# A change to a kernel

A Trainium2 kernel in raw Bass. Each change is traced through the code before it is run; then its result is given, and at the end why.

## The inputs

From the reference program:

~~~python
kernel_name = 'mk_conv_attn_hybrid_d2_conv_nchw512_r4_dbc99f'
~~~

The reference program's inputs, by name, type and shape:

~~~text
x: float32 [16, 128, 28, 28]
L0_conv_dw_w: float32 [128, 1, 3, 3]
L0_conv_dw_b: float32 [128]
L0_conv_bn1_g: float32 [128]
L0_conv_bn1_b: float32 [128]
L0_conv_bn1_m: float32 [128]
L0_conv_bn1_v: float32 [128]
L0_conv_pw_w: float32 [128, 128, 1, 1]
L0_conv_pw_b: float32 [128]
L0_conv_bn2_g: float32 [128]
L0_conv_bn2_b: float32 [128]
L0_conv_bn2_m: float32 [128]
L0_conv_bn2_v: float32 [128]
L1_attn_Wq: float32 [128, 128]
L1_attn_Wk: float32 [128, 128]
L1_attn_Wv: float32 [128, 128]
L1_ffn_Wr: float32 [128, 8]
L1_ffn_W1: float32 [8, 128, 512]
L1_ffn_b1: float32 [8, 512]
L1_ffn_W2: float32 [8, 512, 128]
L1_ffn_b2: float32 [8, 128]
~~~

## The kernel

This version passes the check below. Parts that the changes do not touch are left out, as marked.

~~~python
from contextlib import ExitStack
import concourse.bass as bass
from concourse import mybir
F32 = mybir.dt.float32
F16 = mybir.dt.float16
BF16 = mybir.dt.bfloat16
I32 = mybir.dt.int32
U32 = mybir.dt.uint32
ALU = mybir.AluOpType
ACT = mybir.ActivationFunctionType
AX = mybir.AxisListType
P = 128
IMAGES, SIDE = 16, 28
L = SIDE * SIDE
HALF = L // 2
TOKENS = IMAGES * L
TT, NT = 112, 7
PAD = SIDE + 2
TAPS = 9
PARTS, GROUP_CHANNELS = 4, 32
PLANE = PAD * PAD
EPS = 1e-5
BELOW_QK = 0.25 - 2.0 ** -26
GROUP = 4
DW_THRESH, PW_THRESH = 4.0, 0.001
V_THRESH = 0.3
E, HID = 8, 512
FC = HID // P
WSCALE = 64.0
TILE = 256
REGION = TOKENS + TILE
# ... lines 32 to 34 left out
ROW = 2 * P + 6
SKIP = 1.0e6
MAXT = TOKENS // TILE + 1
BANK = 512
# ... lines 39 to 46 left out
SUM_DEEP, SUM_AHEAD = 4, 2
STORE_BATCHES = 4
TAKE = 16
STORE_DEEP = STORE_BATCHES * DEEP
HELD_AT = (0, 12)
# ... lines 52 to 66 stand in the diff
def build(nc, a, out):
    xs16 = nc.dram_tensor("dispatched_rows", (XROWS, ROW), F16, kind="Internal").ap()
    xs = xs16.bitcast(U32)
    ys = nc.dram_tensor("expert_rows", (2 * TOKENS, P), F32, kind="Internal").ap()
    planes = nc.dram_tensor("conv_planes", (2, 2, P, PLANE), F16, kind="Internal").ap()
    x_img = a["x"].rearrange("b c h w -> b c (h w)")
    out_img = out.rearrange("b c h w -> b c (h w)")
    with ExitStack() as ctx:
        def sb(name, shape, dt):
            return ctx.enter_context(nc.sbuf_tensor(name, shape, dt))
        def sem(name):
            return ctx.enter_context(nc.semaphore(name))
        psum = [ctx.enter_context(nc.psum_tensor(f"pair_{n}", [P, 2 * BANK], F32)) for n in "abcd"]
        pa, pb, pc, pd = psum
        ident = sb("ident", [P, P], F32)
# ... lines 82 to 87 stand in the diff
        chan = sb("chan", [P, 10], F32)
        dw_w = sb("dw_w", [P, PARTS, TAPS], F32)
        dw64 = sb("dw64", [P, PARTS, TAPS], F32)
        dw16 = sb("dw16", [P, PARTS, TAPS], F16)
        same = sb("same", [P, GROUP_CHANNELS], F32)
        bn = sb("bn", [P, 2, 8], F32)
        wr = sb("wr", [P, E], F32)
        wr_c = sb("wr_c", [P, E], F32)
        avg_all = sb("avg_all", [P, P], F32)
# ... lines 97 to 103 left out
        xb = xb_x1[:, 0:2 * L].rearrange("p (u l) -> p u l", u=2)
# ... lines 105 to 107 left out
        plane = conv_y[:, 0:PLANE].bitcast(F16).rearrange("p (n c) -> p n c", n=2)
# ... lines 109 to 117 left out
        st = sb("st", [TT, 2 * NT * 6], F32)
        ln = sb("ln", [TT, 5, 2 * NT], F32)
        var = sb("var", [P, NORMS], F32)
# ... lines 121 to 140 left out
        staged = t2_all[:, IMAGES * L - 2 * E * HID:IMAGES * L].rearrange("p (n e h) -> p n e h", n=2, e=E)
# ... lines 142 to 145 left out
        w_raw = part(4 * P).rearrange("p (n c) -> p n c", n=4)
# ... lines 147 to 149 left out
        base = sb("base", [P, E], F32)
# ... lines 151 to 167 left out
        pad_rows = sb("pad_rows", [P, 2, ROW], F16)
# ... lines 169 to 180 left out
        fetched = p1_area[0:TT, :].rearrange("p (u t k d) -> p u t k d", u=FETCHED, t=NT, k=2)
        later = w1_place[0:TT, 0:(ROW_BUFFERS - FETCHED) * 2 * NT * P].rearrange("p (u t k d) -> p u t k d", u=ROW_BUFFERS - FETCHED, t=NT, k=2)
# ... lines 183 to 189 stand in the diff
            "stats1_ready", "stats2_ready", "var_ready", "root_ready", "norm_ready",
            "t1_ready", "xn1_ready", "xnt_ready", "xt_ready",
            "q_ready", "k_ready", "v_ready", "sq_ready", "sk_ready", "sv_ready",
            "score_ready", "seen_ready", "tri_ready", "att_ready", "t2_ready", "t2_kept_0", "t2_kept_1",
            "t2t_ready", "logit_read", "xn2_ready", "hi_ready", "lo_ready", "chosen_ready", "rank_ready", "rank_read",
            "rows_ready", "sent_0", "sent_1", "gates", "stage_loaded", "w_mean", "w_centred", "b1_loaded", "w_hi_ready", "w_lo_ready",
# ... lines 196 to 207 left out
        def some(value):
            return not (isinstance(value, int) and value <= 0)
# ... lines 210 to 222 left out
        def steps(eng, body, end=STEPS):
            for k in range(LOOP_FROM):
                body(Step(k, k // 2, k % 2))
            with eng.Fori(LOOP_FROM // 2, LOOP_TO // 2) as j:
                body(Step(2 * j, j, 0))
# ... lines 228 to 235 stand in the diff
            return nc.values_load_multi_w_load_instructions(
                entries[0:1, bass.ds(t, count)], engines=[engine], min_val=0, max_val=most,
# ... lines 238 to 242 left out
        def score_pair(t):
            return pa if t in (0, 2, 4) else pc
        @block.sync
# ... lines 246 to 273 stand in the diff
            def stack_high(i, j, u):
                if some(64 * j):
                    gate(f"stacked_{u}", 64 * j)
                if some(i - 1):
                    gate("conv_ready", i - 1)
                gate("xhi_ready", i + 1)
                sp.dma_start(planes[u, 0], plane[:, 0, :]).then_inc(S["high_out"], 16)
            def stack_low(i, u):
# ... lines 282 to 285 left out
                sp.dma_start(planes[u, 1], plane[:, 1, :]).then_inc(S["plane_out"], 16)
# ... lines 287 to 289 left out
            def stack_part(s, u):
                sp.dma_start(stacked[s * GROUP_CHANNELS:(s + 1) * GROUP_CHANNELS, u, :, :],
# ... lines 292 to 308 stand in the diff
                if step.image(0):
                    i, _, u = step.image(0)
                    stack_low(i, u)
                if step.image(0) and (not isinstance(step.k, int) or step.k + 2 < IMAGES):
# ... lines 313 to 318 stand in the diff
            sp.dma_start(b2[1:2, :], b2_tmp[:, 1, :]).then_inc(S["b2_moved"], 16)
            tiles_at = {}
            def take_rows(t):
                count = min(DEEP, TILES - t)
                tiles_at.update(zip(range(t, t + count), table(mybir.EngineType.SP, tile_row, t, count, XROWS - TILE)))
            def load_tile(t):
# ... lines 325 to 328 left out
                sp.dma_start_transpose(xrt[:, slot, :, :], xs16[bass.ds(tiles_at[t], TILE), 0:2 * P]).then_inc(S[f"xrt_loaded_{slot}"], 16)
                if slot == 0 and some(q - 1):
                    sp.wait_ge(S["dest_ready"], q - 1)
                sp.dma_start(fld[:, half, slot, :, :], xs16[bass.ds(tiles_at[t], TILE), 2 * P:ROW].bitcast(F32).rearrange("(s p) c -> p s c", p=P)).then_inc(S[f"fields_{half}"], 16)
# ... lines 333 to 371 left out
        def _(pool):
            G = nc.gpsimd
            done = [0]
            def const(ins):
                done[0] += 1
# ... lines 377 to 412 stand in the diff
            const(G.iota(tcount[:], [[0, E], [TILE, MAXT]], base=0, channel_multiplier=0, allow_small_or_imprecise_dtypes=True))
            settle()
            assert done[0] == POOL_CONSTS, done
            G.memset(pad_rows[:], 0.0).then_inc(S["pad_ready"], 1)
            pool.wait_ge(S["pad_ready"], 1)
            G.memset(pad_rows[:, :, 2 * P:2 * P + 2].bitcast(F32), SKIP).then_inc(S["pad_ready"], 1)
            pool.wait_ge(S["pad_ready"], 2)
            G.memset(pad_rows[:, :, 2 * P + 2:ROW].bitcast(F32), 0.0).then_inc(S["pad_ready"], 1)
# ... lines 421 to 440 left out
            def send_rows(u, t):
                for k in range(2):
                    pool.indirect_dma_start(
                        xs, bass.IndirectOffsetOnAxis(ap=pos[:, u, t, k:k + 1].bitcast(U32), axis=0),
                        rows[:, u, t, :].bitcast(U32), None, bounds_check=rows_end, oob_is_err=False).then_inc(S[f"sent_{u}"], 16)
# ... lines 446 to 459 left out
                        send_rows(i % 2, t - at - 1)
                store_tile(t)
# ... lines 462 to 486 stand in the diff
            def conv(step, i, j, u, first, end):
# ... lines 488 to 492 left out
                for tap in range(first, end):
                    ky, kx = tap // 3, tap % 3
                    for h in range(2):
                        for g in range(PARTS):
                            last = T.matmul(pa[g * GROUP_CHANNELS:(g + 1) * GROUP_CHANNELS, h * BANK:h * BANK + HALF], tap_w[:, g, tap, :],
                                            stacked_rows[:, u, g, ky + 14 * h:ky + 14 * h + 14, kx:kx + SIDE],
                                            start=(tap == 0), stop=(tap == TAPS - 1), tile_position=(0, g * GROUP_CHANNELS))
# ... lines 500 to 505 stand in the diff
                pe.wait_ge(S["h1_ready"], i + 1)
                for h in range(2):
# ... lines 508 to 515 stand in the diff
                for t in range(NT):
                    last = T.transpose(pb[0:TT, t * P:(t + 1) * P], x1[:, u, t * TT:(t + 1) * TT], ident[:])
                last.then_inc(S["t1_ready"], 1)
            def turn_xn(i):
                pe.wait_ge(S["xn1_ready"], i + 1)
                for t in range(NT):
                    last = T.transpose(pb[:, t * P:t * P + TT], xn[:, t, :], ident[0:TT, 0:TT])
                last.then_inc(S["xnt_ready"], 1)
            def project(pair, w, ready):
                for c0, c1 in ((0, BANK), (BANK, L)):
                    last = T.matmul(pair[:, c0:c1], w_t[:, w, :], xt[:, c0:c1], start=True, stop=True)
                last.then_inc(S[ready], 1)
# ... lines 528 to 536 left out
            def values(i):
# ... lines 538 to 540 left out
                for t in range(NT):
                    last = T.matmul(pc[0:TT, t * P:(t + 1) * P], xt[:, t * TT:(t + 1) * TT], w_t[:, 2, :], start=True, stop=True)
                last.then_inc(S["v_ready"], 1)
            def scores(step, i, ts):
                for t in ts:
# ... lines 546 to 549 left out
                    if t == 1:
                        pe.wait_ge(S["sv_ready"], i + 1)
                        if step.image(0):
                            pe.wait_ge(S["gvar_ready"], i + 4)
# ... lines 554 to 557 left out
                    for c0 in range(0, width, BANK):
                        c1 = min(c0 + BANK, width)
                        last = T.matmul(score_pair(t)[0:TT, c0:c1], sk[:, t * TT:(t + 1) * TT], sq[:, t * TT + c0:t * TT + c1], start=True, stop=True)
                    last.then_inc(S["score_ready"], 1)
            def attend(i):
                pe.wait_ge(S["tri_ready"], i + 1)
                pe.wait_ge(S["sv_ready"], i + 1)
                for h in range(2):
                    tiles = [t for t in range(NT) if t * TT < (h + 1) * HALF]
                    for t in tiles:
                        l0 = max(t * TT, h * HALF)
# ... lines 569 to 575 stand in the diff
                    T.transpose(pd[0:TT, t * P:(t + 1) * P], t2[:, u, t * TT:(t + 1) * TT], ident[:])
            def logits(u):
                for t in range(NT):
                    last = T.matmul(pd[0:TT, LOGITS + t * E:LOGITS + (t + 1) * E], t2[:, u, t * TT:(t + 1) * TT], wr_c[:], start=True, stop=True)
                last.then_inc(S["t2t_ready"], 1)
            def rank(i, pair):
                pe.wait_ge(S["chosen_ready"], i + 1)
                T.matmul(pair[:, 0:(NT + 1) * E], before[0:TT, :], chosen[:, :], start=True, stop=False)
                for t in range(NT):
                    n_after = NT - t
                    last = T.matmul(pair[:, (t + 1) * E:(NT + 1) * E].rearrange("p (t e) -> p t e", e=E), ones[0:TT, :],
                                    chosen[:, t * E:(t + 1) * E].rearrange("p (k e) -> p k e", k=1).broadcast_to([TT, n_after, E]),
                                    start=False, stop=(t == NT - 1))
# ... lines 589 to 600 stand in the diff
                if add:
# ... lines 602 to 627 left out
            def held_t2(i):
# ... lines 629 to 634 left out
                for t in range(NT):
                    last = T.matmul(pa[0:TT, LOGITS + t * E:LOGITS + (t + 1) * E], t2[:, i % 2, t * TT:(t + 1) * TT], wr_c[:], start=True, stop=True)
# ... lines 637 to 642 left out
            def hidden(t):
# ... lines 644 to 648 left out
                for f in range(FC):
                    for m, (wp, xp) in enumerate(((0, 0), (0, 1), (1, 0))):
                        last = T.matmul(hp[:, f * TILE:(f + 1) * TILE], w1[:, wp, bass.ds(w0 + f * P, P)],
# ... lines 652 to 654 left out
            def output(t):
# ... lines 656 to 659 left out
                for s in range(2):
# ... lines 661 to 663 left out
                    for f in range(FC):
                        for m, (wp, gp) in enumerate(((0, 0), (1, 0), (0, 1))):
                            last = T.matmul(dst, ghl[:, t % 2, gp, f * TILE + s * P:f * TILE + (s + 1) * P],
# ... lines 667 to 677 left out
            for t in range(TILES):
                for i in range(HELD, IMAGES):
                    if t == HELD_AT[i - HELD]:
                        held_t2(i)
                    if t == HELD_AT[i - HELD] + 8:
                        pe.wait_ge(S["xn2_ready"], i + 1)
# ... lines 684 to 689 left out
            def turn_sum(i):
# ... lines 691 to 693 left out
                for t in range(NT):
                    last = T.transpose(psum[i % SUM_DEEP][:, t * P:t * P + TT], ysum[:, i % SUM_DEEP, t, :], ident[0:TT, 0:TT])
                last.then_inc(S["yt_ready"], 1)
            for i in range(IMAGES):
                turn_sum(i)
        @block.scalar
# ... lines 700 to 713 stand in the diff
                A.activation(xn64[:, :], xb[:, u, :], ACT.Identity, scale=gs[:, 22:23], bias=shift[:, GN:GN + 1]).then_inc(S["xn_ready"], 1)
# ... lines 715 to 724 stand in the diff
                A.activation(h1[:, :].rearrange("p (h c) -> p h c", h=2), halves(pa), ACT.Relu,
                             scale=bn[:, 0, 2:3], bias=bn[:, 0, 7:8]).then_inc(S["h1_ready"], 1)
            def second_relu(i):
                if some(i):
                    act.wait_ge(S["x1_ready"], i)
                act.wait_ge(S["pw_ready"], i + 1)
                A.activation(h2[:, :].rearrange("p (h c) -> p h c", h=2), halves(pd), ACT.Relu,
                             scale=bn[:, 1, 6:7], bias=bn[:, 1, 7:8]).then_inc(S["h2_ready"], 1)
            def norm_rows(out_, pair, n0, ts, done, width=P):
                for t in ts:
                    last = A.activation(out_[:, t, 0:width], pair[0:TT, t * P:t * P + width], ACT.Identity,
                                        scale=rstd[0:TT, n0 + t:n0 + t + 1], bias=shift[0:TT, n0 + t:n0 + t + 1])
                if NT - 1 in ts:
                    last.then_inc(S[done], 1)
# ... lines 739 to 744 left out
            def see(i, ts):
                for t in ts:
# ... lines 747 to 750 left out
                    A.activation(seen[:, t * L + t * TT:(t + 1) * L], score_pair(t)[0:TT, 0:L - t * TT], ACT.Sign).then_inc(S["seen_ready"], 1)
            def over_threshold(out_, pair, i, ready, done):
                act.wait_ge(S[ready], i + 1)
                A.activation(out_, pair[:, 0:L], ACT.Relu, bias=below_qk[:, 0:1]).then_inc(S[done], 1)
            def high_rows(i, j, u):
                if some(16 * 2 * NT * j):
                    act.wait_ge(S[f"sent_{u}"], 16 * 2 * NT * j)
                act.wait_ge(S["xn2_ready"], i + 1)
                A.activation(rows[:, u, :, 0:P], xf[:, :, :], ACT.Identity).then_inc(S["hi_ready"], 1)
            def high_weights(j):
                act.wait_ge(S["w_centred"], j + 1)
                act.wait_ge(S["b1_loaded"], 16 * j + 16)
                A.activation(w1[:, 0, bass.ds(j * HID, HID)], staged[:, 0, j, :], ACT.Copy, scale=WSCALE).then_inc(S["w_hi_ready"], 1)
                A.activation(w2[:, 0, bass.ds(j * HID, HID)], staged[:, 1, j, :], ACT.Copy, scale=WSCALE).then_inc(S["w_hi_ready"], 1)
            def deviations(step):
                act.wait_ge(S["var_ready"], step.k + 1)
                A.activation(root[:, :], var[:, :], ACT.Sqrt).then_inc(S["root_ready"], 1)
            def body(step):
                norm, cnv, add, att, moe = (step.image(d) for d in range(5))
# ... lines 770 to 777 left out
                if add:
                    if some(add[0]):
                        act.wait_ge(S["xnt_ready"], add[0])
                    norm_rows(xn, pb, 0, range(NT), "xn1_ready")
# ... lines 782 to 787 stand in the diff
                    first_relu(cnv[0])
                if moe:
                    if some(moe[0]):
# ... lines 791 to 798 stand in the diff
                    over_threshold(sk[:, :], pa, add[0], "k_ready", "sk_ready")
                    over_threshold(sq[:, :], pb, add[0], "q_ready", "sq_ready")
# ... lines 801 to 804 left out
            def gelu(t):
# ... lines 806 to 808 left out
                for h in range(2):
                    act.wait_ge(S["h_ready"], 2 * t + h + 1)
                    A.activation(half_of(g, t, h), hp[:, h * BANK:(h + 1) * BANK], ACT.Gelu, scale=1.0 / WSCALE).then_inc(S["g_ready"], 1)
# ... lines 812 to 849 left out
        def _(dve):
            V = nc.vector
            class Chain:
                def __init__(self, name, base):
                    self.name, self.base, self.n = name, base, 0
                def __call__(self, ins, part=None, image=None):
                    ins.then_inc(S[self.name], 1)
                    self.n += 1
                    if part is not None:
                        group_sums(part, image)
                    dve.wait_ge(S[self.name], self.base + self.n)
# ... lines 861 to 864 left out
            def newton(link, v, r, t0, t1, out_):
                link(V.reciprocal(out_, r))
# ... lines 867 to 891 stand in the diff
                link(V.tensor_tensor(dw64[half:P, :, :], dw64[half:P, :, :], dw16[half:P, :, :], ALU.subtract))
                V.tensor_tensor(tap_w[:, :, :, :].rearrange("p g t c -> p (g t) c"), bc_mid(same[:, :], PARTS * TAPS),
                                bc_last(dw64[:, :, :].rearrange("p g t -> p (g t)"), GROUP_CHANNELS), ALU.mult).then_inc(S["taps_ready"], 1)
            def group_sums(part, image):
# ... lines 896 to 902 left out
                elif part == 1:
                    V.bn_stats(gst[:, 6:12], xb[:, u, HALF:L]).then_inc(S["dve_w"], 1)
# ... lines 905 to 922 left out
                V.tensor_scalar(gs[:, 16:17], pc[:, 0:1], -0.25, None, ALU.mult).then_inc(S["gvar_ready"], 1)
                dve.wait_ge(S["gvar_ready"], i + 1)
                V.scalar_tensor_tensor(out=var[:, GN:GN + 1], in0=gs[:, 14:15], scalar=gs[:, 16:17], in1=gs[:, 15:16], op0=ALU.mult, op1=ALU.add)
            def token_stats(pair, n0, done):
                for t in range(NT):
                    last = V.bn_stats(st[:, 6 * (n0 + t):6 * (n0 + t) + 6], pair[0:TT, t * P:(t + 1) * P])
# ... lines 929 to 1017 left out
            def place(link, i, u, pair):
                dve.wait_ge(S["rank_ready"], i + 1)
                link(V.tensor_tensor(rt3(7), pair[0:TT, 0:NT * E].rearrange("p (t e) -> p t e", e=E), bc_mid(base[0:TT, :], NT), ALU.add))
                V.tensor_tensor(base[:, :], base[:, :], pair[:, NT * E:(NT + 1) * E], ALU.add).then_inc(S["rank_read"], 1)
# ... lines 1022 to 1026 left out
                V.tensor_copy(pos[:, u, :, :].rearrange("p t k -> p k t"), rs[:, 10:12, :]).then_inc(S["rows_ready"], 1)
                assert link.n == DVE_STEPS["z"], link.n
# ... lines 1029 to 1037 stand in the diff
                    V.scalar_tensor_tensor(out=w[:, 1, bass.ds(j * HID, HID)], in0=staged[:, stage, j, :], scalar=WSCALE,
                                           in1=w[:, 0, bass.ds(j * HID, HID)], op0=ALU.mult, op1=ALU.subtract).then_inc(S["w_lo_ready"], 1)
            def body(step):
# ... lines 1041 to 1048 stand in the diff
                    dve.wait_ge(S["t2t_ready"], moe[0] + 1)
                    token_stats(pd, NT, "stats2_ready")
                if add:
                    dve.wait_ge(S["t1_ready"], add[0] + 1)
                    token_stats(pb, 0, "stats1_ready")
                if step.normed():
                    variances(norm_link, step)
                if moe:
                    take_logits(moe[0], pd)
# ... lines 1058 to 1064 stand in the diff
                    z_link = route(*moe, following, att)
                else:
# ... lines 1067 to 1072 left out
                if add:
                    spikes(sv[:, :], pc[0:TT, 0:NT * P], add[0], V_THRESH, "v_ready", "sv_ready")
# ... lines 1075 to 1084 stand in the diff
                    keep_early()
                if isinstance(step.k, int) and step.k == EARLY_IMAGES + 4:
                    early_tables()
            def counts(link, from_, shift_, compare, into):
                link(V.scalar_tensor_tensor(out=tsmall[:, 0, :], in0=descend[:, :], scalar=float(REGION), in1=from_, op0=ALU.mult, op1=ALU.add))
                link(V.tensor_scalar(tsmall[:, 1, :], tsmall[:, 0, :], -float(E * REGION + shift_), None, ALU.add))
# ... lines 1091 to 1124 left out
            def late_tables(part):
# ... lines 1126 to 1144 left out
                elif part == 5:
# ... lines 1146 to 1148 left out
                    V.tensor_copy(pad_at[:, :], base[:, :]).then_inc(S["tables_late"], 1)
                    dve.wait_ge(S["tables_late"], 1)
            def split_b2():
                V.tensor_scalar(b2_tmp[:, 0, :], b2_raw[:, :], WSCALE, None, ALU.mult).then_inc(S["b2_split"], 1)
                dve.wait_ge(S["b2_split"], 1)
                V.scalar_tensor_tensor(out=b2_tmp[:, 1, :], in0=b2_raw[:, :], scalar=WSCALE, in1=b2_tmp[:, 0, :],
# ... lines 1155 to 1160 stand in the diff
                first = q * DEEP
                place, uses = q % STORE_BATCHES, q // STORE_BATCHES
                if some(uses):
# ... lines 1164 to 1169 left out
                V.scalar_tensor_tensor(out=arg[:, half, 0:count, :], in0=mine[:, half, 0:count, :], scalar=0.5, in1=f[:, :, :, 2],
                                       op0=ALU.subtract, op1=ALU.mult).then_inc(S["arg_ready"], 1)
# ... lines 1172 to 1259 left out
~~~

## The check

Each version is built for the chip and then run in the instruction-level simulator with its race detector on. The run must end, and the outputs must be finite and agree with the reference within bounds. A version can fail by a data race, a semaphore race, a deadlock, NaN or inf, wrong values, a read of memory that it has not written, or a refusal by the build. The simulator fills memory that was never written with NaN and refuses most reads of bytes that still belong to an earlier tile.

## Change 1, to the kernel above

~~~diff
--- before.py
+++ after.py
@@ -52,15 +52,18 @@
 LATE_TABLES_AT = 26
 LATE_PARTS = 6
 PADS_AT = 44
-POOL_CONSTS = 31
-W_LOADS = 20
+POOL_CONSTS, FIRST_CONSTS = 31, 5
+W_LOADS = 16
 GELU_HALF = FC // 2
-WEIGHTS_FROM, WEIGHTS_TO = 1, E + 1
+WEIGHTS_AT = {2: (0, 1), 3: (2, 3), 4: (4, 5), 5: (6,), 6: (7,)}
+SPARE_AT = 3
 CHANNEL_PARAMETERS = ("dw_b", "pw_b", "bn1_g", "bn1_b", "bn1_m", "bn1_v", "bn2_g", "bn2_b", "bn2_m", "bn2_v")
 GN = 2 * NT
 LOGITS = NT * P
 NORMS = 2 * NT + 1
 STEPS = IMAGES + 3
+OVER_FIRST = (IMAGES * L - 2 * E * HID) // L
+assert max(WEIGHTS_AT) < OVER_FIRST + 3 < 10
 LOOP_FROM, LOOP_TO = 10, IMAGES - 2
 SUM_PARTS = 7
 DVE_STEPS = {"x": 4, "norm": 7, "z": 16}
@@ -82,6 +85,7 @@
         ident16 = sb("ident16", [P, P], F16)
         group_avg = sb("group_avg", [P, P], F32)
         before = sb("before", [P, P], BF16)
+        table_warm = sb("table_warm", [P, 1], F32)
         ones = sb("ones", [P, P], BF16)
         causal = sb("causal", [P, TT], BF16)
         w_t = sb("w_t", [P, 4, P], F32)
@@ -183,7 +187,7 @@
         ysum = w2_place[0:TT, 0:SUM_DEEP * NT * P].rearrange("p (u t d) -> p u t d", u=SUM_DEEP, t=NT)
         o = seen_g[:, 0:2 * SUM_DEEP * L].bitcast(F32).rearrange("p (u l) -> p u l", u=SUM_DEEP)
         S = {n: sem(n) for n in (
-            "w_loaded", "pool_const", "w_turned", "w_copied", "consts_ready", "bn_var", "bn_root",
+            "w_loaded", "dw_loaded", "pool_const", "w_turned", "w_copied", "consts_ready", "bn_var", "bn_root",
             "dve_taps", "taps_ready", "dve_set", "b2_split", "b2_moved",
             "x_loaded_0", "x_loaded_1", "again_0", "again_1", "gstat_ready", "gmean_ready", "gvar_ready", "xn_ready", "xhi_ready", "xlo_ready", "high_out", "plane_out", "stacked_0", "stacked_1", "tile_gate", "plane_gate", "conv_ready",
             "h1_ready", "pwm_ready", "pw_ready", "h2_ready", "x1_ready",
@@ -228,8 +232,8 @@
                 body(Step(2 * j + 1, j, 1))
             for k in range(LOOP_TO, end):
                 body(Step(k, k // 2, k % 2))
-        def with_weights(step):
-            return isinstance(step.k, int) and WEIGHTS_FROM <= step.k < WEIGHTS_TO
+        def weights_of(step):
+            return WEIGHTS_AT.get(step.k, ()) if isinstance(step.k, int) else ()
         def table(engine, entries, t, count, most):
             if isinstance(t, int):
                 count = min(count, TILES - t)
@@ -246,28 +250,27 @@
         def _(sp):
             sp.dma_start(xb[:, 0, :], x_img[0]).then_inc(S["x_loaded_0"], 16)
             with nc.allow_non_contiguous_dma(reason="small parameters"):
+                for s in range(PARTS):
+                    rows_of_part = slice(s * GROUP_CHANNELS, (s + 1) * GROUP_CHANNELS)
+                    sp.dma_start(dw_w[rows_of_part, :, :], a["L0_conv_dw_w"].rearrange("(g p) k h w -> p g (k h w)", p=GROUP_CHANNELS)).then_inc(S["dw_loaded"], 16)
+                sp.dma_start(xb[:, 1, :], x_img[1]).then_inc(S["x_loaded_1"], 16)
                 for n, name in enumerate(("L1_attn_Wq", "L1_attn_Wk", "L1_attn_Wv")):
                     sp.dma_start(w_raw[:, n, :], a[name]).then_inc(S["w_loaded"], 16)
                 sp.dma_start(w_raw[:, 3, :], a["L0_conv_pw_w"].rearrange("o c h w -> o (c h w)")).then_inc(S["w_loaded"], 16)
-                for s in range(PARTS):
-                    rows_of_part = slice(s * GROUP_CHANNELS, (s + 1) * GROUP_CHANNELS)
-                    sp.dma_start(dw_w[rows_of_part, :, :], a["L0_conv_dw_w"].rearrange("(g p) k h w -> p g (k h w)", p=GROUP_CHANNELS)).then_inc(S["w_loaded"], 16)
-                for n, name in list(enumerate(CHANNEL_PARAMETERS))[:5]:
-                    sp.dma_start(chan[:, n:n + 1], a["L0_conv_" + name].rearrange("(c k) -> c k", k=1)).then_inc(S["w_loaded"], 16)
                 sp.dma_start(wr[:, :], a["L1_ffn_Wr"]).then_inc(S["w_loaded"], 16)
                 sp.dma_start(b2_raw[:, :], a["L1_ffn_b2"].rearrange("(k e) d -> k (e d)", k=1)).then_inc(S["w_loaded"], 16)
-            sp.dma_start(xb[:, 1, :], x_img[1]).then_inc(S["x_loaded_1"], 16)
             sp.dma_start(x1[:, 0, :], x_img[0]).then_inc(S["again_0"], 16)
             sp.dma_start(x1[:, 1, :], x_img[1]).then_inc(S["again_1"], 16)
-            for e in range(E):
-                sp.dma_start(staged[:, 0, e, :], a["L1_ffn_W1"][e]).then_inc(S["stage_loaded"], 16)
-                sp.dma_start(staged[:, 1, e, :].rearrange("p (f d) -> p f d", f=FC),
-                             a["L1_ffn_W2"][e].rearrange("(f p) d -> p f d", p=P)).then_inc(S["stage_loaded"], 16)
-            sp.wait_ge(S["pad_ready"], 3)
+            def stage_weights(n):
+                sp.dma_start(staged[:, 0, n, :], a["L1_ffn_W1"][n]).then_inc(S["stage_loaded"], 16)
+                sp.dma_start(staged[:, 1, n, :].rearrange("p (f d) -> p f d", f=FC),
+                             a["L1_ffn_W2"][n].rearrange("(f p) d -> p f d", p=P)).then_inc(S["stage_loaded"], 16)
             spare = TILES - LEAST_TILES + 1
-            for n in range(spare):
-                r0 = E * REGION + n * TILE
-                sp.dma_start(xs[r0:r0 + TILE, :].rearrange("(s p) c -> p s c", p=P), pad_rows[:, :, :].bitcast(U32)).then_inc(S["padded"], 16)
+            def pad_spare_tiles():
+                sp.wait_ge(S["pad_ready"], 3)
+                for n in range(spare):
+                    r0 = E * REGION + n * TILE
+                    sp.dma_start(xs[r0:r0 + TILE, :].rearrange("(s p) c -> p s c", p=P), pad_rows[:, :, :].bitcast(U32)).then_inc(S["padded"], 16)
             def gate(name, value):
                 sp.wait_ge(S[name], value)
                 sp.sem_inc(S["plane_gate"], 1)
@@ -292,17 +295,16 @@
                              planes[u, s % 2].rearrange("(g p) x -> p g x", p=GROUP_CHANNELS)).then_inc(S[f"stacked_{u}"], 16)
             def body(step):
                 j = step.j
-                if with_weights(step):
-                    n = step.k - WEIGHTS_FROM
+                for n in weights_of(step):
                     sp.wait_ge(S["w_mean"], n + 1)
                     sp.dma_start(staged[P - 1:P, 0, n, :], a["L1_ffn_b1"][n:n + 1]).then_inc(S["b1_loaded"], 16)
-                    if n == E - 1:
-                        sp.wait_ge(S["w_lo_ready"], 2 * E)
                 if step.image(0):
                     stack_high(*step.image(0))
                 if step.image(3):
                     i, _, u = step.image(3)
                     sp.wait_ge(S["t2_ready"], i + 1)
+                    if isinstance(i, int) and i == OVER_FIRST:
+                        sp.wait_ge(S["w_lo_ready"], 2 * E)
                     sp.dma_start(t2_all[:, bass.ds(i * L, L)], t2[:, u, :]).then_inc(S[f"t2_kept_{u}"], 16)
                     if not isinstance(i, int) or i + 2 < IMAGES:
                         sp.dma_start(x1[:, u, :], x_img[bass.ds(i + 2, 1)].rearrange("a c l -> c (a l)")).then_inc(S[f"again_{u}"], 16)
@@ -313,6 +315,11 @@
                     i, _, u = step.image(0)
                     sp.wait_ge(S["xn_ready"], i + 1)
                     sp.dma_start(xb[:, u, :], x_img[bass.ds(i + 2, 1)].rearrange("a c l -> c (a l)")).then_inc(S[f"x_loaded_{u}"], 16)
+                if isinstance(step.k, int):
+                    for n in WEIGHTS_AT.get(step.k + 1, ()):
+                        stage_weights(n)
+                    if step.k == SPARE_AT:
+                        pad_spare_tiles()
             steps(sp, body, STEPS - 1)
             sp.wait_ge(S["b2_split"], 2)
             sp.dma_start(b2[0:1, :], b2_tmp[:, 0, :]).then_inc(S["b2_moved"], 16)
@@ -377,36 +384,39 @@
                 ins.then_inc(S["pool_const"], 1)
             def settle():
                 pool.wait_ge(S["pool_const"], done[0])
+            ga = group_avg[:].rearrange("p (g r) -> p g r", r=GROUP)
+            const(G.memset(group_avg[:], 1.0 / GROUP))
+            const(G.memset(st[:], 0.0))
+            const(G.memset(var[:], 1.0))
+            settle()
+            const(G.affine_select(out=ga, in_=ga, compare_op=ALU.is_ge, fill=0.0, base=0, pattern=[[-GROUP, P // GROUP], [0, GROUP]], channel_multiplier=1))
+            settle()
+            const(G.affine_select(out=ga, in_=ga, compare_op=ALU.is_ge, fill=0.0, base=GROUP - 1, pattern=[[GROUP, P // GROUP], [0, GROUP]], channel_multiplier=-1))
+            assert done[0] == FIRST_CONSTS, done
+            const(G.memset(plane[:, :, :], 0.0))
             const(G.memset(ident[:], 0.0))
             const(G.memset(upto[:], 1.0))
             const(G.memset(region_step[:], float(REGION)))
             const(G.memset(ident16[:], 0.0))
-            const(G.memset(group_avg[:], 1.0 / GROUP))
             const(G.memset(before[:], 1.0))
             const(G.memset(causal[:], 1.0))
             const(G.memset(ones[:], 1.0))
             const(G.memset(avg_all[:], 1.0 / P))
-            const(G.memset(plane[:, :, :], 0.0))
             const(G.memset(two_rows[:], 1.0))
             const(G.memset(below_qk[:], -BELOW_QK))
             const(G.memset(b2[:], 0.0))
             const(G.memset(chosen[:], 0.0))
             const(G.memset(xf[:], 1.0))
-            const(G.memset(st[:], 0.0))
-            const(G.memset(var[:], 1.0))
             const(G.iota(base[:], [[REGION, E]], base=0, channel_multiplier=0, allow_small_or_imprecise_dtypes=True))
             const(G.iota(descend[:], [[-1, E]], base=E, channel_multiplier=0, allow_small_or_imprecise_dtypes=True))
             const(G.iota(token[:], [[1, NT]], base=0, channel_multiplier=NT, allow_small_or_imprecise_dtypes=True))
             settle()
             const(G.affine_select(out=ident[:], in_=ident[:], compare_op=ALU.not_equal, fill=1.0, base=0, pattern=[[-1, P]], channel_multiplier=1))
             const(G.affine_select(out=ident16[:], in_=ident16[:], compare_op=ALU.not_equal, fill=1.0, base=0, pattern=[[-1, P]], channel_multiplier=1))
-            ga = group_avg[:].rearrange("p (g r) -> p g r", r=GROUP)
-            const(G.affine_select(out=ga, in_=ga, compare_op=ALU.is_ge, fill=0.0, base=0, pattern=[[-GROUP, P // GROUP], [0, GROUP]], channel_multiplier=1))
             const(G.affine_select(out=before[:], in_=before[:], compare_op=ALU.is_gt, fill=0.0, base=0, pattern=[[1, P]], channel_multiplier=-1))
             const(G.affine_select(out=causal[:], in_=causal[:], compare_op=ALU.is_ge, fill=0.0, base=0, pattern=[[1, TT]], channel_multiplier=-1))
             const(G.affine_select(out=two_rows[:], in_=two_rows[:], compare_op=ALU.is_ge, fill=0.0, base=1, pattern=[[0, P]], channel_multiplier=-1))
             settle()
-            const(G.affine_select(out=ga, in_=ga, compare_op=ALU.is_ge, fill=0.0, base=GROUP - 1, pattern=[[GROUP, P // GROUP], [0, GROUP]], channel_multiplier=-1))
             const(G.affine_select(out=upto[:], in_=upto[:], compare_op=ALU.is_ge, fill=0.0, base=0, pattern=[[1, 2 * E], [-1, 2 * E]], channel_multiplier=0))
             const(G.memset(region_step[:, E - 1:E], -float((E - 1) * REGION)))
             const(G.iota(tile_no[:], [[1, TILES]], base=0, channel_multiplier=0, allow_small_or_imprecise_dtypes=True))
@@ -462,25 +472,31 @@
         @block.tensor
         def _(pe):
             T = nc.tensor
-            pe.wait_ge(S["pool_const"], POOL_CONSTS)
-            pe.wait_ge(S["w_loaded"], 16 * W_LOADS)
-            for n in range(4):
-                last = T.transpose(pa[:, n * P:(n + 1) * P], w_raw[:, n, :], ident[:])
-            last.then_inc(S["w_turned"], 1)
-            T.matmul(pc[:, 0:E], avg_all[:], wr[:], start=True, stop=True).then_inc(S["w_turned"], 1)
-            pe.wait_ge(S["w_copied"], 2)
+            pe.wait_ge(S["pool_const"], FIRST_CONSTS)
+            def turn_weights():
+                pe.wait_ge(S["pool_const"], POOL_CONSTS)
+                pe.wait_ge(S["w_loaded"], 16 * W_LOADS)
+                for n in range(4):
+                    last = T.transpose(pa[:, n * P:(n + 1) * P], w_raw[:, n, :], ident[:])
+                last.then_inc(S["w_turned"], 1)
+                pe.wait_ge(S["gvar_ready"], 1)
+                T.matmul(pc[:, 0:E], avg_all[:], wr[:], start=True, stop=True).then_inc(S["w_turned"], 1)
+                pe.wait_ge(S["w_copied"], 2)
             def group_mean(i):
                 if some(i - 2):
                     pe.wait_ge(S["sv_ready"], i - 2)
                 pe.wait_ge(S["gstat_ready"], i + 1)
                 T.matmul(pc[:, 0:2], group_avg[:], gs[:, 8:10], start=True, stop=True).then_inc(S["gmean_ready"], 1)
-            def weight_mean(n):
-                pe.wait_ge(S["stage_loaded"], 32 * E)
-                if some(n):
-                    pe.wait_ge(S["w_hi_ready"], 2 * n)
-                if some(n - 1):
-                    pe.wait_ge(S["sq_ready"], n - 1)
-                T.matmul(pb[:, 0:BANK], avg_all[:], staged[:, 0, n, :], start=True, stop=True).then_inc(S["w_mean"], 1)
+            def weight_mean(n, k):
+                pe.wait_ge(S["stage_loaded"], 32 * len([m for s in WEIGHTS_AT for m in WEIGHTS_AT[s] if s <= k]))
+                if n == WEIGHTS_AT[k][0]:
+                    pe.wait_ge(S["h2_ready"], k - 1)
+                    if some(n):
+                        pe.wait_ge(S["w_centred"], n)
+                    if k >= 5:
+                        pe.wait_ge(S["xn2_ready"], k - 4)
+                h = n - WEIGHTS_AT[k][0]
+                T.matmul(pd[:, h * BANK:(h + 1) * BANK], avg_all[:], staged[:, 0, n, :], start=True, stop=True).then_inc(S["w_mean"], 1)
             def gate(name, value):
                 pe.wait_ge(S[name], value)
                 pe.sem_inc(S["tile_gate"], 1)
@@ -500,6 +516,8 @@
                 if end == TAPS:
                     last.then_inc(S["conv_ready"], 1)
             def pointwise(step, i):
+                if weights_of(step):
+                    pe.wait_ge(S["w_centred"], weights_of(step)[-1] + 1)
                 if step.image(4):
                     pe.wait_ge(S["xn2_ready"], i - 2)
                 pe.wait_ge(S["pwm_ready"], i + 1)
@@ -508,8 +526,6 @@
                     last = T.matmul(pd[:, h * BANK:h * BANK + HALF], pw_masked[:], h1[:, h * HALF:(h + 1) * HALF], start=True, stop=True)
                 last.then_inc(S["pw_ready"], 1)
             def turn_x1(step, i, u):
-                if with_weights(step):
-                    pe.wait_ge(S["w_centred"], step.k - WEIGHTS_FROM + 1)
                 if some(i):
                     pe.wait_ge(S["sq_ready"], i)
                 pe.wait_ge(S["x1_ready"], i + 1)
@@ -569,7 +585,9 @@
                         last = T.matmul(pc[:, h * BANK + l0 - h * HALF:h * BANK + HALF], sv[:, t * P:(t + 1) * P],
                                         seen[:, t * L + l0:t * L + (h + 1) * HALF], start=(t == 0), stop=(t == tiles[-1]))
                 last.then_inc(S["att_ready"], 1)
-            def turn_t2(i, u):
+            def turn_t2(step, i, u):
+                if weights_of(step):
+                    pe.wait_ge(S["w_centred"], weights_of(step)[-1] + 1)
                 pe.wait_ge(S["h2_ready"], min(i + 3, IMAGES) if isinstance(i, int) else i + 3)
                 pe.wait_ge(S["t2_ready"], i + 1)
                 for t in range(NT):
@@ -589,12 +607,14 @@
                 last.then_inc(S["rank_ready"], 1)
             def body(step):
                 norm, cnv, add, att, moe = (step.image(d) for d in range(5))
-                if with_weights(step):
-                    weight_mean(step.k - WEIGHTS_FROM)
+                for n in weights_of(step):
+                    weight_mean(n, step.k)
                 if norm:
                     group_mean(norm[0])
+                if isinstance(step.k, int) and step.k == 0:
+                    turn_weights()
                 if moe:
-                    turn_t2(moe[0], moe[2])
+                    turn_t2(step, moe[0], moe[2])
                     logits(moe[2])
                 if att:
                     scores(step, att[0], (0, 1))
@@ -700,14 +720,15 @@
         def _(act):
             A = nc.scalar
             with nc.allow_non_contiguous_dma(reason="small parameters"):
-                for n, name in list(enumerate(CHANNEL_PARAMETERS))[5:]:
+                for n, name in enumerate(CHANNEL_PARAMETERS):
                     act.dma_start(chan[:, n:n + 1], a["L0_conv_" + name].rearrange("(c k) -> c k", k=1)).then_inc(S["w_loaded"], 16)
-            act.wait_ge(S["pool_const"], POOL_CONSTS)
-            act.wait_ge(S["bn_var"], 1)
-            A.activation(bn[:, :, 1], bn[:, :, 0], ACT.Sqrt).then_inc(S["bn_root"], 1)
+            act.wait_ge(S["pool_const"], FIRST_CONSTS)
+            A.activation(table_warm[:, :], group_avg[:, 0:1], ACT.Sqrt)
+            def block_deviations():
+                act.wait_ge(S["bn_var"], 1)
+                A.activation(bn[:, :, 1], bn[:, :, 0], ACT.Sqrt).then_inc(S["bn_root"], 1)
             def halves(pair):
                 return pair[:, :].rearrange("p (h c) -> p h c", h=2)[:, :, 0:HALF]
-            act.wait_ge(S["consts_ready"], 1)
             def normalise(i, u):
                 if some(i):
                     act.wait_ge(S["xlo_ready"], i)
@@ -715,10 +736,14 @@
             def high_plane(i):
                 if some(16 * i):
                     act.wait_ge(S["plane_out"], 16 * i)
+                elif isinstance(i, int):
+                    act.wait_ge(S["pool_const"], POOL_CONSTS)
                 act.wait_ge(S["xn_ready"], i + 1)
                 A.activation(padx[:, 0, 1:1 + SIDE, 1:1 + SIDE], xn64[:, :].rearrange("p (h w) -> p h w", w=SIDE),
                              ACT.Identity).then_inc(S["xhi_ready"], 1)
             def first_relu(i):
+                if isinstance(i, int) and i == 0:
+                    act.wait_ge(S["consts_ready"], 1)
                 if some(i):
                     act.wait_ge(S["pw_ready"], i)
                 act.wait_ge(S["conv_ready"], i + 1)
@@ -782,6 +807,8 @@
                 if norm:
                     normalise(norm[0], norm[2])
                     high_plane(norm[0])
+                if isinstance(step.k, int) and step.k == 0:
+                    block_deviations()
                 if add:
                     copy_xt(add[0])
                 if cnv:
@@ -791,8 +818,8 @@
                         act.wait_ge(S["lo_ready"], moe[0])
                     norm_rows(xf, pd, NT, range(NT), "xn2_ready", P - 1)
                     high_rows(*moe)
-                if with_weights(step):
-                    high_weights(step.k - WEIGHTS_FROM)
+                for n in weights_of(step):
+                    high_weights(n)
                 if cnv:
                     second_relu(cnv[0])
                 if add:
@@ -867,25 +894,28 @@
                 link(V.scalar_tensor_tensor(out=t0, in0=out_, scalar=-0.5, in1=out_, op0=ALU.mult, op1=ALU.mult))
                 link(V.tensor_tensor(t1, t0, v, ALU.mult))
                 link(V.scalar_tensor_tensor(out=out_, in0=t1, scalar=1.5, in1=out_, op0=ALU.add, op1=ALU.mult))
-            dve.wait_ge(S["pool_const"], POOL_CONSTS)
-            dve.wait_ge(S["w_loaded"], 16 * W_LOADS)
-            link = Chain("dve_set", 0)
             chan_bn = chan[:, 2:10].rearrange("p (l k) -> p l k", l=2)
-            V.tensor_scalar(bn[:, :, 0], chan_bn[:, :, 3], EPS, None, ALU.add).then_inc(S["bn_var"], 1)
-            dve.wait_ge(S["bn_root"], 1)
-            dve.wait_ge(S["bn_var"], 1)
-            newton(link, bn[:, :, 0], bn[:, :, 1], bn[:, :, 3], bn[:, :, 4], bn[:, :, 5])
-            link(V.tensor_tensor(bn[:, :, 6], bn[:, :, 5], chan_bn[:, :, 0], ALU.mult))
-            link(V.tensor_tensor(bn[:, :, 3], chan[:, 0:2], chan_bn[:, :, 2], ALU.subtract))
-            link(V.tensor_tensor(bn[:, :, 4], bn[:, :, 3], bn[:, :, 6], ALU.mult))
-            link(V.tensor_tensor(bn[:, :, 7], bn[:, :, 4], chan_bn[:, :, 1], ALU.add))
-            dve.wait_ge(S["w_turned"], 2)
-            V.tensor_copy(w_t[:, :, :].rearrange("p n c -> p (n c)"), pa[:, 0:4 * P]).then_inc(S["w_copied"], 1)
-            V.tensor_tensor(wr_c[:, :], wr[:, :], pc[:, 0:E], ALU.subtract).then_inc(S["w_copied"], 1)
-            V.tensor_scalar(bn[:, 0, 2:3], bn[:, 0, 6:7], 1.0 / (WSCALE * WSCALE), None, ALU.mult).then_inc(S["consts_ready"], 1)
+            def block_variances():
+                dve.wait_ge(S["w_loaded"], 16 * W_LOADS)
+                V.tensor_scalar(bn[:, :, 0], chan_bn[:, :, 3], EPS, None, ALU.add).then_inc(S["bn_var"], 1)
+            def block_scales():
+                link = Chain("dve_set", 0)
+                dve.wait_ge(S["bn_root"], 1)
+                dve.wait_ge(S["bn_var"], 1)
+                newton(link, bn[:, :, 0], bn[:, :, 1], bn[:, :, 3], bn[:, :, 4], bn[:, :, 5])
+                link(V.tensor_tensor(bn[:, :, 6], bn[:, :, 5], chan_bn[:, :, 0], ALU.mult))
+                link(V.tensor_tensor(bn[:, :, 3], chan[:, 0:2], chan_bn[:, :, 2], ALU.subtract))
+                link(V.tensor_tensor(bn[:, :, 4], bn[:, :, 3], bn[:, :, 6], ALU.mult))
+                link(V.tensor_tensor(bn[:, :, 7], bn[:, :, 4], chan_bn[:, :, 1], ALU.add))
+                dve.wait_ge(S["w_turned"], 2)
+                V.tensor_copy(w_t[:, :, :].rearrange("p n c -> p (n c)"), pa[:, 0:4 * P]).then_inc(S["w_copied"], 1)
+                V.tensor_tensor(wr_c[:, :], wr[:, :], pc[:, 0:E], ALU.subtract).then_inc(S["w_copied"], 1)
+                V.tensor_scalar(bn[:, 0, 2:3], bn[:, 0, 6:7], 1.0 / (WSCALE * WSCALE), None, ALU.mult).then_inc(S["consts_ready"], 1)
             def make_taps():
                 link = Chain("dve_taps", 0)
                 half = PARTS // 2 * GROUP_CHANNELS
+                dve.wait_ge(S["pool_const"], POOL_CONSTS)
+                dve.wait_ge(S["dw_loaded"], 16 * PARTS)
                 V.tensor_reduce(same[:, :], ident[:, :].rearrange("p (s c) -> p c s", s=PARTS), AX.X, ALU.add)
                 link(V.tensor_scalar(dw64[:, :, :], dw_w[:, :, :], WSCALE, None, ALU.mult))
                 link(V.tensor_copy(dw16[:, :, :], dw64[:, :, :]))
@@ -1029,9 +1059,9 @@
             def low_rows(i, u):
                 dve.wait_ge(S["hi_ready"], i + 1)
                 V.tensor_tensor(rows[:, u, :, P:2 * P], xf[:, :, :], rows[:, u, :, 0:P], ALU.subtract).then_inc(S["lo_ready"], 1)
-            def centre_weights(j):
+            def centre_weights(j, h):
                 dve.wait_ge(S["w_mean"], j + 1)
-                V.tensor_tensor(staged[0:P - 1, 0, j, :], staged[0:P - 1, 0, j, :], pb[0:P - 1, 0:BANK], ALU.subtract).then_inc(S["w_centred"], 1)
+                V.tensor_tensor(staged[0:P - 1, 0, j, :], staged[0:P - 1, 0, j, :], pd[0:P - 1, h * BANK:(h + 1) * BANK], ALU.subtract).then_inc(S["w_centred"], 1)
             def low_weights(j):
                 dve.wait_ge(S["w_hi_ready"], 2 * j + 2)
                 for w, stage in ((w1, 0), (w2, 1)):
@@ -1041,8 +1071,8 @@
                 norm, cnv, add, att, moe = (step.image(d) for d in range(5))
                 following = step.image(-1) if not isinstance(step.k, int) or step.k + 1 < IMAGES else None
                 norm_link = Chain("dve_norm", DVE_STEPS["norm"] * step.k)
-                if with_weights(step):
-                    centre_weights(step.k - WEIGHTS_FROM)
+                for h, n in enumerate(weights_of(step)):
+                    centre_weights(n, h)
                 if norm:
                     group_variance(norm[0])
                 if moe:
@@ -1058,7 +1088,9 @@
                 if step.normed():
                     scales(norm_link, step, pd)
                 if isinstance(step.k, int) and step.k == 0:
+                    block_variances()
                     make_taps()
+                    block_scales()
                 if att:
                     hide_later(att[0])
                 if moe:
@@ -1075,10 +1107,10 @@
                 if moe:
                     place(z_link, moe[0], moe[2], pb)
                     low_rows(moe[0], moe[2])
-                if with_weights(step):
-                    low_weights(step.k - WEIGHTS_FROM)
                 if cnv:
                     add_block(*cnv)
+                for n in weights_of(step):
+                    low_weights(n)
                 if isinstance(step.k, int) and step.k == 2:
                     split_b2()
                 if isinstance(step.k, int) and step.k == EARLY_IMAGES + 3:
@@ -1155,6 +1187,7 @@
                                        op0=ALU.mult, op1=ALU.subtract).then_inc(S["b2_split"], 1)
             for part in range(SUM_PARTS):
                 group_sums(part, (0, 0, 0))
+            dve.wait_ge(S["pool_const"], FIRST_CONSTS)
             steps(dve, body)
             def fields(q, half):
                 f = fld[:, half, :, :, :]
~~~

### Trace

1. Hunks in order.
 - Constants: `FIRST_CONSTS` 5, `W_LOADS` 20 to 16, `WEIGHTS_AT` (experts two, two, two, one, one at steps 2 to 6), `SPARE_AT`, `OVER_FIRST`.
 - `table_warm` tile, `dw_loaded` semaphore, `weights_of`.
 - SP preamble: `dw_w` counts on `dw_loaded`; all `chan` loads move to ACT; expert staging and spare pads move into the steps.
 - SP body: b1 loads loop over the experts of a step; the `w_lo_ready` wait moves to image `OVER_FIRST`; staging at the end of step k for step k+1.
 - Pool: `group_avg`, `st`, `var` first, then the rest.
 - PE: `turn_weights` inside step 0; `weight_mean` moves from `pb` to halves of `pd`; new waits in `pointwise` and `turn_t2`, one dropped from `turn_x1`.
 - ACT: table warm-up, `block_deviations` in step 0, later waits for constants, `high_weights` looped.
 - DVE: setup split in three, centring from `pd`, `low_weights` after `add_block`.

2. Counts. `w_loaded` gets 3 + 1 + 1 + 1 = 6 from SP and 10 from ACT, so 16 equals `W_LOADS`. `dw_loaded` gets 4 increments of 16 and is awaited at `16 * PARTS` = 64. Pool's first group is three memsets and two selects, 5, which the assert confirms. The constants moved only in order, so 31 stands.

3. Do the early waits at 5 admit a reader too soon? The Pool increments are one stream, and the two `settle()` calls put increments 1 to 4 before the fifth instruction. The sixth, `memset(plane)`, follows without a settle, and the Trainium skill says GpSimd's queue is strict FIFO, though its cores do not barrier. An instruction completes when all eight cores are done, and each core takes instructions in order, so the sixth cannot complete before the fifth. Readers of later constants wait separately: `high_plane(0)`, `make_taps` and `turn_weights` all wait for `POOL_CONSTS`. Closed.

4. Step 0 for a cycle. PE does `group_mean(0)`, then `turn_weights`, which needs the constants, loads and `gvar_ready` 1. DVE reaches `group_variance(0)` first in its step, so that arrives. DVE then runs `block_variances`, `make_taps`, `block_scales`; the last needs `bn_root`, which ACT gives in `block_deviations` after `high_plane(0)`. That needs `xn_ready` 1, whose scales come earlier on DVE. `w_turned` 2 comes from PE without needing `bn`. PE then waits for `w_copied` 2, sent by DVE before it leaves `block_scales`. No cycle. `first_relu(0)` waits for `consts_ready`. The `pc` matmul is behind `gvar_ready`, so DVE's read of the group mean is over.

5. Does the new `pd` use collide? At k=2, `h2_ready` is awaited at 1: image 0 was in the conv stage at step 1, so `second_relu(0)` is its reader. At k=5, `xn2_ready` at 1 covers image 0's normalisation from step 4. Logits sit from column 896, in the second bank; steps 5 and 6 have one expert, so columns 0 to 511 only. Later writers `pointwise` and `turn_t2` wait for `w_centred` of the last expert. The first expert of each step waits for `w_centred` n. Closed.

6. Overlay of `staged` on `t2_all`: start 12544 - 8192 = 4352, and 4352 // 784 = 5. Image 5 spans 3920 to 4703 and is the first to overlap. It is stored at SP step 8, behind `w_lo_ready` 16, which DVE completes in step 6. The assert gives 6 < 8 < 10. Closed.

7. `stage_loaded` is now awaited at intermediate counts by DMAs sharing it. Can a later batch meet the wait? At the end of step 1 SP issues experts 0 and 1: four DMAs, 64. PE at step 2 waits for 64, everything issued. SP's step 2 begins with `w_mean` 1 and 2, both after that PE wait, and only at its end issues experts 2 and 3. At step 3 the wait is 128, at 4 it is 192, then 224 and 256, each again the full amount issued. Closed.

8. `b1_loaded` gets the same question. SP at step 2:
 - n=0: `sp.wait_ge(S["w_mean"], n + 1)` at 1, then the b1 DMA to `staged[P - 1:P, 0, 0, :]`, +16.
 - n=1: wait at 2, then the DMA to `staged[P - 1:P, 0, 1, :]`, +16 on the same semaphore.
 ACT at step 2 runs `high_weights(0)`: `act.wait_ge(S["b1_loaded"], 16 * j + 16)` at 16, then reads `staged[:, 0, 0, :]`, row 127 included.
 What holds the second DMA until ACT has passed 16? Only `w_mean` 2. PE's `weight_mean(1, 2)` is not the first of its step, so it skips the `if n == WEIGHTS_AT[k][0]` waits; `stage_loaded` 64 is already met. It follows `weight_mean(0, 2)` at once and writes the other bank of `pd`. No ACT instruction is upstream of it.

9. So two DMAs are in flight on `b1_loaded`, with 32 possible and a wait at 16. The Trainium skill says that SDMA engines finish independently, that completion is not FIFO per issuing engine, and that two DMAs in flight on one semaphore can fill each other's count. Expert 1's increments, or a mixture, can satisfy ACT's wait while expert 0's bias row is still landing. SP itself never waits on expert 0's DMA between the two.

10. Was this ordered before? The old `weight_mean(n)` waited for `w_hi_ready` at `2 * n`, so ACT had consumed expert n-1's bias before `w_mean` n+1 let SP issue the next one. The change removes that wait, and its replacement, `w_centred` n, is sent by DVE and does not depend on the bias load. Across steps the gap also exists: `w_mean` 3 needs `w_centred` 2 and `h2_ready` 2, and ACT runs `high_weights(1)` ahead of `second_relu` in step 2, so there ACT is past 32. Only pairs within steps 2, 3 and 4 are exposed: thresholds 16, 48 and 80.

11. Remaining places. `w_hi_ready` and `w_lo_ready` come from single in-order engines. `table_warm` reads `group_avg` after 5 and has no printed reader. Spare pads wait for `pad_ready` 3 as before. The new DVE operand `pd[0:P-1, ...]` is a single PSUM input beside an SBUF one, and one bank wide, so legal.

12. Ranking. Setup order, banks, overlay and staging counts close. The fault is `b1_loaded` at 16 in step 2, which either of two unordered DMAs can meet. The unordered read of row 127 is its consequence, so the wait itself is the first thing a detector should name. The forecast is a semaphore race.

Verdict before the run: it fails with a semaphore race (chance of passing: 8 in 100).

### Result

The version failed with a semaphore race.

~~~text
SemaphoreRace: Activation (I-17721) waits for semaphore $172 b1_loaded >= 16, which can be met by SP (I-103) (incremented it to 16) and also by SP (I-105) (incremented it to 32): on hardware the wait may pass after either.
~~~

## Trying a fix

Steps 8 to 10 hold. I-17721 is the wait in high_weights(0) for $172 b1_loaded >= 16; I-103 and I-105 are SP's bias loads of experts 0 and 1, raising it to 16 and 32. Each wait must count every bias load its step issues; experts 2 to 5 need the same.

~~~diff
--- before.py
+++ after.py
@@ -783,7 +783,7 @@
                 act.wait_ge(S["xn2_ready"], i + 1)
                 A.activation(rows[:, u, :, 0:P], xf[:, :, :], ACT.Identity).then_inc(S["hi_ready"], 1)
-            def high_weights(j):
+            def high_weights(j, loaded):
                 act.wait_ge(S["w_centred"], j + 1)
-                act.wait_ge(S["b1_loaded"], 16 * j + 16)
+                act.wait_ge(S["b1_loaded"], 16 * loaded)
                 A.activation(w1[:, 0, bass.ds(j * HID, HID)], staged[:, 0, j, :], ACT.Copy, scale=WSCALE).then_inc(S["w_hi_ready"], 1)
                 A.activation(w2[:, 0, bass.ds(j * HID, HID)], staged[:, 1, j, :], ACT.Copy, scale=WSCALE).then_inc(S["w_hi_ready"], 1)
@@ -820,5 +820,5 @@
                     high_rows(*moe)
                 for n in weights_of(step):
-                    high_weights(n)
+                    high_weights(n, weights_of(step)[-1] + 1)
                 if cnv:
                     second_relu(cnv[0])
~~~

The waits become 32, 64, 96, 112 and 128, all that SP has issued by each step. The next step's loads follow w_mean, whose PE wait for h2_ready k - 1 puts them after second_relu and thus after these waits. Both loads of a step are issued without needing ACT's high_weights, so no cycle arises. The remaining risk is a second fault hidden behind the first, likely in overlays or waits in left-out lines. Chance of passing: 84 in 100.

The patched version passed the check.

The pass confirms that the full counts close the race; the patched version was not run on a chip. The patch cures the fault by making the waits ask for 32, 64 and 96 in steps 2 to 4. It gives up one overlap there: ACT can no longer scale the first expert's weights while the second bias load is in flight. The counts 112 and 128 are what the single-expert steps already had. The risk that the forecast placed in left-out lines was a guess, and no second fault showed.

## Why change 1 failed

The deciding rule is on the Trainium skill's DMA page: two DMAs in flight that share a semaphore can fill each other's count, so only the full amount issued shows that the data has landed. Before the change, PE's wait for `w_hi_ready` at `2 * n` in `weight_mean(n)` kept one bias load in flight. The change drops that wait, so a chip could read row 127 of expert 0, 2 or 4 before it lands; not run on a chip.

The trace in hindsight. The forecast was right. Steps 8 and 9 decided it, and step 10 found the removed `w_hi_ready` wait; its exposed thresholds recount as 16, 48 and 80, for experts 0, 2 and 4.

Two sentences are loose. Step 8's "No ACT instruction is upstream of it" holds only for ACT's step 2: `weight_mean(0, 2)`, ahead of it on PE, waits for `h2_ready` 1, which ACT sends in step 1. Step 10's "Across steps the gap also exists" reads as the opposite of its own evidence, which shows that ACT is past 32 before the next batch, so the order across steps is kept.

The message confirms the pair at 16; those at 48 and 80 follow from the same code but are not named. Step 4 leans on the left-out insides of `group_variance` and `scales`, and step 12's claim about what a detector names first was a guess that the message bears out.

To carry over. When a change batches DMAs that used to be issued one at a time on one semaphore, check every increment that a wait does not count: it must be ordered after that wait or after the increments that the wait counts. Where neither order holds, count it too, or give the DMAs separate semaphores. Check also whether a removed wait on the consumer was what kept only one DMA in flight.
